# A change to a kernel

A Trainium2 kernel in raw Bass. Each change is traced through the code before it is run; then its result is given, and at the end why.

## The inputs

From the reference program:

~~~python
kernel_name = 'mk_perceiver_d1_seqx_r2_258c3a'
~~~

The reference program's inputs, by name, type and shape:

~~~text
x: float32 [16, 64, 512]
ctx_1024: float32 [16, 1601, 512]
mask_BxSxS2_ik1: int32 [16, 64, 1601]
L0_xattn_gamma: float32 [512]
L0_xattn_beta: float32 [512]
L0_attn_W_qkv: float32 [1536, 512]
L0_attn_W_out: float32 [512, 512]
L0_ffn_router_w: float32 [8, 512]
L0_ffn_expert_w1: float32 [8, 2048, 512]
L0_ffn_expert_w2: float32 [8, 512, 2048]
~~~

## The kernel

This version passes the check below. Parts that the changes do not touch are left out, as marked.

~~~python
from contextlib import ExitStack
import concourse.bass as bass
from concourse import mybir
ALU = mybir.AluOpType
ACT = mybir.ActivationFunctionType
AX = mybir.AxisListType
F32 = mybir.dt.float32
F32R = mybir.dt.float32r
I32 = mybir.dt.int32
P = 128
BATCH, SEQ, D = 16, 64, 512
T = 1601
TILES = BATCH * SEQ // P
KC = D // P
BLK = 512
CHUNKS = -(-T // P)
T_REST = T - (CHUNKS - 1) * P
NBLK = -(-T // BLK)
# ... lines 19 to 22 left out
TOP_K = 2
TOKENS = TILES * P
SLOTS = (TOP_K * TOKENS + EXPERTS * (P - 1)) // P
ROOM = TOKENS // P + 1
PLACES = EXPERTS * ROOM
ROW = 16
WIDTHS = (288, 320, 288, 272, 256, 248, 240, 240)
# ... lines 30 to 35 left out
UP_BANKS = 3
TURN = 7
# ... lines 38 to 44 left out
C_ID, C_TRI, C_ONE, C_ME, C_SPARE, C_EXP = 0, P, 2 * P, 3 * P, 3 * P + 1, 3 * P + 2
# ... lines 46 to 51 left out
RESTS = 3
LAST = TILES - 1
def fill_order():
# ... lines 55 to 57 left out
    for kind in ("xq", "rest0", "rest1", "qr"):
# ... lines 59 to 62 left out
    for kind in ("xq", "rest0", "rest1"):
        yield kind, 1, 0
    for r in range(1, TILES):
        for n in range(NBLK):
            yield "p", r - 1, n
        for kind, t in (("logit", r - 3), ("xn", r - 2), ("qr", r), ("rank", r - 3), ("g", r - 2), ("s", r - 2),
                        ("u", r - 2), ("pt", r - 2), ("out", r - 2), ("xq", r + 1), ("rest0", r + 1),
                        ("rest1", r + 1), ("xr", r - 2)):
            if 0 <= t < TILES:
                yield kind, t, 0
# ... lines 73 to 81 stand in the diff
def by_act(kind, t, n):
    if kind == "xn":
        return t != LAST
    return n % 2 == 0 if kind in ("wq", "wk", "m") else kind not in ("out", "qr", "logit", "rank", "pt")
ACTS = [by_act(kind, t, n) for kind, t, n in FILLS]
def filled_at(kind, t, n=0):
    return FILL[kind, t, n] + 1
def copied_at(kind, t, n=0):
    i = FILL[kind, t, n]
    return ACTS[i], ACTS[:i + 1].count(ACTS[i])
def bank_at(kind, t, n=0):
    return NBLK + FILL[kind, t, n] % BANKS
def bank_before(kind, t, n=0):
# ... lines 95 to 102 left out
        self.engine, self.semaphore, self.before, self.n = engine, semaphore, 0, 0
    def then_next(self, instruction):
        instruction.then_inc(self.semaphore, 1)
        self.n += 1
        self.engine.wait_ge(self.semaphore, self.before + self.n)
    def enter(self, turn, per_turn):
        self.start = self.before + self.n
        self.before, self.n, self.per_turn = turn * per_turn + self.start, 0, per_turn
    def leave(self, turns):
        assert self.n == self.per_turn, self.n
        self.before, self.n = self.start + turns * self.per_turn, 0
def tiles_in(width):
    return [(a, min(P, width - a)) for a in range(0, width, P)]
PER_CHUNK = [FC] * len(KINDS)
# ... lines 117 to 122 stand in the diff
class Window:
    def __init__(self, kind, turn=None):
        self.kind, self.turn, self.width = kind, turn, KINDS[kind]
        self.tiles = tiles_in(self.width)
        self.turned = self.width > 2 * P
        self.par, self.ring = kind % 2, kind % 4
    def at(self, per_window, k=0):
        base = sum(per_window[:self.kind]) + k
        return base if self.turn is None else self.turn * per_window[self.kind] + base
STATIC = [Window(kind) for kind in range(EXPERTS)]
# ... lines 133 to 138 left out
def yb_of(w, t):
    return (w.at(PER_TILE, t)) % 2 if w.turn is None else 0
def adds_before(w, half):
    if w.turn is None:
# ... lines 143 to 150 stand in the diff
    same = [v for v in STATIC[:w.kind] if not v.turned and (w.turned or v.par == w.par)]
    return same[-1].at(PER_TILE, len(same[-1].tiles)) if same else 0
def build(nc, x, ctx_in, ctx_turned, mask, gamma, beta, w_qkv, w_out, w_router, w1, w2, consts, acc):
    tokens_x = nc.dram_tensor("tokens_x", (TOKENS + P, D), F32, kind="Internal").ap()
    slots_m = nc.dram_tensor("slots_m", (PLACES * P, ROW), F32, kind="Internal").ap()
    with ExitStack() as stack:
        def sb(name, shape, dt=F32):
            return stack.enter_context(nc.sbuf_tensor(name, shape, dt))
        def sem(name):
            return stack.enter_context(nc.semaphore(name))
# ... lines 161 to 164 left out
        zeros = sb("zeros", [P, D])
        row_no = sb("row_no", [P, PLACES], I32)[:]
        with nc.sbuf_tensor("arena", [P, 45704], F32) as arena:
            pass
        with (nc.sbuf_tensor("before_raw", [P, 13312], F32), nc.sbuf_tensor("w_raw_a", [P, 6, WBLK], F32) as w_raw_a,
              nc.sbuf_tensor("w_raw_b", [P, 2, WBLK], F32) as w_raw_b):
            pass
        high_c = sb("high_c", [P, 2, WBLK], F32R)
        h_ring = sb("h_ring", [P, RING, 2, WIDEST], F32R)
# ... lines 174 to 195 left out
        ident = cst[:, C_ID:C_ID + P]
        before_me = cst[:, C_TRI:C_TRI + P]
        ones = cst[:, C_ONE:C_ONE + P]
# ... lines 199 to 206 left out
        xn = arena[:, 4096:4608]
# ... lines 208 to 210 left out
        xr = [arena[:, 6144 + i * D:6144 + (i + 1) * D] for i in range(2)]
        xrT = view(7168, KC, P)
# ... lines 213 to 227 left out
        xq = arena[:, 40064:40064 + D]
        att = arena[:, 40576:40576 + D]
        gam = arena[:, 41088:41088 + D]
# ... lines 231 to 236 stand in the diff
        w_raw = [w_raw_a[:, j, :] for j in range(6)] + [w_raw_b[:, j, :] for j in range(2)]
        w_low = [low_a[:, j, :] for j in range(6)] + [low_b[:, j, :] for j in range(2)]
# ... lines 239 to 246 left out
        at = [0]
        def rt(*dims):
            n = dims[0] * (dims[1] if len(dims) == 2 else 1)
            a = route[:, at[0]:at[0] + n]
            at[0] += n
            return a.rearrange("p (a b) -> p a b", a=dims[0]) if len(dims) == 2 else a
        logit, logit2, tmp, rank = rt(EXPERTS), rt(EXPERTS), rt(EXPERTS), rt(EXPERTS)
# ... lines 254 to 256 left out
        both = [rt(EXPERTS) for _ in range(2)]
        cum = [rt(EXPERTS) for _ in range(TILES + 1)]
# ... lines 259 to 263 left out
        ahead = [rt(3, ROW) for _ in range(4)]
        room_row, capacity = rt(EXPERTS), rt(EXPERTS)
        count, key, place = rt(EXPERTS), rt(EXPERTS), rt(EXPERTS)
        pairs, pairs2 = rt(EXPERTS, EXPERTS), rt(EXPERTS, EXPERTS)
        order_f, count_p, over, lots, base = (rt(EXPERTS) for _ in range(5))
        step_order, step_base, ends = rt(EXPERTS), rt(EXPERTS), rt(EXPERTS + 1)
        over_i, lots_i = rt(EXPERTS).bitcast(I32), rt(EXPERTS).bitcast(I32)
        order_i, row_i = rt(EXPERTS).bitcast(I32), rt(EXPERTS).bitcast(I32)
# ... lines 272 to 277 stand in the diff
        def bank(i, n=1):
            return ps[:, i * BLK:(i + n) * BLK]
        x_in, x1_in, x_rest_in, cst_in, gb_in = sem("x_in"), sem("x1_in"), sem("x_rest_in"), sem("cst_in"), sem("gb_in")
        wq_in, wk_in, wv_in, wo_in, rw_in = sem("wq_in"), sem("wk_in"), sem("wv_in"), sem("wo_in"), sem("rw_in")
        ctx_here = [sem(f"ctx_here{b}") for b in range(NBLK - 1)]
        ctx_last_here = [sem(f"ctx_last_here{b}") for b in range(NBLK - 1)]
        ctxT_here = [sem(f"ctxT_here{b}") for b in range(NBLK - 1)]
# ... lines 285 to 288 left out
        filled = sem("filled")
# ... lines 290 to 292 left out
        masked = sem("masked")
        negtop_ready = sem("negtop_ready")
        exp_done = sem("exp_done")
        pv_block = sem("pv_block")
# ... lines 297 to 303 stand in the diff
        top_ready = sem("top_ready")
        xn2_ready = sem("xn2_ready")
# ... lines 306 to 308 left out
        sent, acc_set = sem("sent"), sem("acc_set")
        count_done = sem("count_done")
        places_free = sem("places_free")
        x_out = [sem(f"x_out{i}") for i in range(2)]
# ... lines 313 to 318 stand in the diff
        x_turned, x_high_ready, x_ready = sem("x_turned"), sem("x_high_ready"), sem("x_ready")
        up_done, gelu_done = sem("up_done"), sem("gelu_done")
        h_high_ready, h_ready = sem("h_high_ready"), sem("h_ready")
# ... lines 322 to 332 left out
        def wait_past(eng, semaphore, value):
            if not isinstance(value, int) or value > 0:
                eng.wait_ge(semaphore, value)
        def tile_of(j):
            return res[:, j * D:(j + 1) * D]
        def runs(j):
            return 0 <= j < TILES
        def carry_waits(dve):
            dve.memset(small[:, 20:21], 0.0)
        def carry_pool_waits(pool, own, column=22):
# ... lines 343 to 347 left out
        def wait_copied(eng, kind, t, n=0):
# ... lines 349 to 351 left out
        def _(sp):
# ... lines 353 to 361 left out
            def load_rest(p):
                if p >= RESTS:
                    sp.wait_ge(pv_block, summed_at(p - RESTS, NBLK - 1))
# ... lines 365 to 377 left out
            def store_sum(t):
                act, count = copied_at("out", t)
                sp.wait_ge(copied[act], count)
                sp.dma_start(acc[t * P:(t + 1) * P, :], tile_of(t)).then_inc(acc_set, 16)
            def store_token(t):
                sp.wait_ge(xn2_ready, t + 1)
                sp.dma_start(tokens_x[t * P:(t + 1) * P, :], xr[t % 2]).then_inc(x_out[t % 2], 16)
# ... lines 385 to 393 left out
            sp.wait_ge(filled, filled_at("wk", 0, KC - 1))
            sp.dma_start(raw_v, w_qkv[:, 2 * WBLK:].rearrange("p (k h) -> p k h", k=KC)).then_inc(wv_in, 16)
            sp.dma_start(raw_out, w_out.rearrange("p (k h) -> p k h", k=KC)).then_inc(wo_in, 16)
            load_mask(1)
# ... lines 398 to 405 stand in the diff
                         x[2 * P:, :].rearrange("(t p) d -> p t d", p=P)).then_inc(x_rest_in, 16)
            load_rest(2)
            load_mask(2)
            sp.wait_ge(filled, filled_at("vo", 0, KC - 1))
            load_ctx(0, 1)
            load_ctx(0, 2)
            for r in range(1, TILES):
                if runs(r + 1):
# ... lines 414 to 421 stand in the diff
                        load_rest(r + 2)
                if r == LAST:
                    for blk in range(NBLK - 1):
# ... lines 425 to 439 stand in the diff
            sp.wait_ge(order_ready, 1)
            for w in STATIC[1:]:
                e = sp.value_load(order_i[0:1, w.kind:w.kind + 1], min_val=0, max_val=EXPERTS - 1)
                before = STATIC[w.kind - 1]
# ... lines 444 to 460 left out
        def _(pool):
            own = Steps(pool, p_own)
            def bounds(p):
# ... lines 464 to 467 left out
                pool.tensor_scalar(bound, mask_sb, 0, MASKED - LIMIT, ALU.is_equal, ALU.mult).then_inc(bound_ready, 1)
            def add_bias(j):
                pool.wait_ge(xq_ready, j + 1)
                carry_pool_waits(pool, own)
                pool.tensor_tensor(tile_of(j), tile_of(j), bet, ALU.add).then_inc(biased, 1)
            def places_kept(t):
                pool.wait_ge(sent, t * (16 * TOP_K))
                if t < LAST:
                    pool.tensor_tensor(small[:, 40 + t:41 + t], small[:, 21:22], small[:, 21:22], ALU.add
                                       ).then_inc(places_free, 1)
            def send(t):
                par = t % 2
                if 1 <= t < LAST:
                    places_kept(t)
                pool.wait_ge(gates_ready, t + 1)
                pool.wait_ge(pos_ready, t + 1)
                carry_pool_waits(pool, own)
                for n in range(TOP_K):
                    where = bass.IndirectOffsetOnAxis(ap=pos[par][:, n:n + 1], axis=0)
                    pool.indirect_dma_start(out=slots_m, out_offset=where, in_=meta[par][:, n, :], in_offset=None
                                            ).then_inc(sent, 16)
            pool.iota(row_no, pattern=[[1, PLACES]], base=0, channel_multiplier=PLACES).then_inc(row_counted, 1)
            own.then_next(pool.memset(small[:, 21:22], 0.0))
            for n in range(2):
                pool.memset(small[:, 24 + n:25 + n], 0.0).then_inc(places_free, 1)
            bounds(0)
# ... lines 494 to 522 stand in the diff
                for t, (a, m) in enumerate(w.tiles):
                    pool.wait_ge(y_ready, w.at(PER_TILE, t + 1))
                    carry_pool_waits(pool, own)
                    pool.indirect_dma_start(
                        out=acc, out_offset=bass.IndirectOffsetOnAxis(ap=ahead[w.ring][:, t, :].bitcast(I32)[0:m, 1:2],
                                                                      axis=0),
# ... lines 529 to 535 stand in the diff
                if w.kind == 2:
                    pool.wait_ge(acc_set, 16 * (TILES + 1))
                if w.kind >= 2:
                    add(STATIC[w.kind - 2])
            pool.wait_ge(more_ready, 1)
            more = in_use(pool)
            add(STATIC[-2])
# ... lines 543 to 557 left out
        def _(pe):
            att_ps = bank(NBLK - 1)
            def open_fill(kind, t, n=0):
                if (prev := bank_before(kind, t, n)) is not None:
                    act, count = prev
                    pe.wait_ge(copied[act], count)
                return bank(bank_at(kind, t, n))
            def turn_weights(kind, raw, hc):
                o = open_fill(kind, 0, hc)
                for k in range(KC):
                    mm = pe.transpose(o[:, k * P:(k + 1) * P], raw[:, k, hc * P:(hc + 1) * P], ident)
                mm.then_inc(filled, 1)
            def fold(kind, left, right):
                for m in range(KC):
                    o = open_fill(kind, 0, m)
                    for hc in range(KC):
                        mm = pe.matmul(o, left[:, hc, m * P:(m + 1) * P], right[:, hc, :],
                                       start=(hc == 0), stop=(hc == KC - 1))
                    mm.then_inc(filled, 1)
            def turn_rows(kind, t, rows):
                o = open_fill(kind, t)
                for k in range(KC):
                    mm = pe.transpose(o[:, k * P:(k + 1) * P], rows[:, k * P:(k + 1) * P], ident)
# ... lines 581 to 584 left out
            def turn_rest(p):
                pe.wait_ge(rest_here[p % RESTS], p // RESTS * 32 + 32)
                for b in range(2):
                    o = open_fill(f"rest{b}", p)
                    for k in range(KC):
                        mm = pe.transpose(o[:, k * P:k * P + T_REST], rest[p % RESTS][0:T_REST, b, k * P:(k + 1) * P],
                                          ident[0:T_REST, 0:T_REST])
                    mm.then_inc(filled, 1)
            def scores(p, blk):
# ... lines 594 to 598 left out
                for k in range(KC):
                    for b in range(2):
                        mm = pe.matmul(bank(blk)[64 * b:64 * b + 64, :], xqT[:, k, 64 * b:64 * b + 64],
                                       ctxT[blk][:, b, k, :], start=(k == 0), stop=(k == KC - 1))
                mm.then_inc(scored, 1)
            def rest_scores(p):
                wait_copied(pe, "rest1", p)
                o = open_fill("qr", p)
                for k in range(KC):
                    for b in range(2):
                        mm = pe.matmul(o[64 * b:64 * b + 64, 0:T_REST], xqT[:, k, 64 * b:64 * b + 64],
                                       ctxT_rest[:, b, k, :], start=(k == 0), stop=(k == KC - 1))
                mm.then_inc(filled, 1)
            def turn_prob(j):
                pe.wait_ge(exp_done, j + 1)
                for n, blk in enumerate(PV_ORDER):
                    o = open_fill("p", j, n)
                    for c in range(4 * blk, min(4 * blk + 4, CHUNKS)):
                        m = P if c < CHUNKS - 1 else T_REST
                        rows = prob_by_row[:, blk, c % 4, :] if blk < NBLK - 1 else prob[:, c * P:T]
                        mm = pe.transpose(o[0:m, (c % 4) * P:(c % 4 + 1) * P], rows, ident)
                    mm.then_inc(filled, 1)
            def sums(j, blk):
# ... lines 622 to 632 left out
                for c in chunks:
                    m = P if c < CHUNKS - 1 else T_REST
                    for b in range(2):
                        here = ctxb_last if j == LAST else ctxb
                        rows = here[blk][:, b, c % 4, :] if blk < NBLK - 1 else rest[j % RESTS][0:T_REST, b, :]
                        mm = pe.matmul(att_ps[64 * b:64 * b + 64, :], probT[0:m, c, 64 * b:64 * b + 64], rows,
# ... lines 639 to 644 left out
            def keys(t):
                wait_copied(pe, "xn", t)
                o = open_fill("g", t)
                for hc in range(KC):
                    for k in range(KC):
                        mm = pe.matmul(o[:, hc * P:(hc + 1) * P], scores_w[:, k, hc * P:(hc + 1) * P], xnT[:, k, :],
                                       start=(k == 0), stop=(k == KC - 1))
                mm.then_inc(filled, 1)
            def own_scores(t):
                wait_copied(pe, "g", t)
                o = open_fill("s", t)
                for k in range(KC):
                    for b in range(2):
                        q = slice(64 * b, 64 * b + 64)
                        mm = pe.matmul(o[q, q], gT[:, k, q], xnT[:, k, q], start=(k == 0), stop=(k == KC - 1))
                mm.then_inc(filled, 1)
            def values(t):
                wait_copied(pe, "xn", t)
                o = open_fill("u", t)
                for k in range(KC):
                    mm = pe.matmul(o, xnT[:, k, :], values_w[:, k, :], start=(k == 0), stop=(k == KC - 1))
                mm.then_inc(filled, 1)
            def turn_own_probs(t):
                wait_copied(pe, "s", t)
                o = open_fill("pt", t)
                pe.transpose(o[:, 0:P], pr, ident).then_inc(filled, 1)
            def weigh(t):
                wait_copied(pe, "pt", t)
                wait_copied(pe, "u", t)
                o = open_fill("out", t)
                pe.matmul(o, prT, uu, start=True, stop=True).then_inc(filled, 1)
            def turn_second(t):
                pe.wait_ge(xn2_ready, t + 1)
                turn_rows("xr", t, xr[t % 2])
            def router(t):
                wait_copied(pe, "xr", t)
                if t == 0:
                    pe.wait_ge(rw_in, 16)
                o = open_fill("logit", t)
                for k in range(KC):
                    mm = pe.matmul(o[:, 0:EXPERTS], xrT[:, k, :], rw_sb[:, k, :], start=(k == 0), stop=(k == KC - 1))
                mm.then_inc(filled, 1)
            def ranks(t):
# ... lines 688 to 698 stand in the diff
                turn_weights("wq", raw_q, hc)
            pe.wait_ge(wk_in, 16)
# ... lines 701 to 757 left out
            ranks(LAST - 2)
# ... lines 759 to 761 left out
            values(LAST - 1)
            turn_own_probs(LAST - 1)
# ... lines 764 to 792 stand in the diff
            def turn_y(w, t):
                a, m = w.tiles[t]
# ... lines 795 to 797 left out
                else:
                    pe.wait_ge(y_ready, w.at(PER_TILE, t))
                for d in range(KC):
                    mm = pe.transpose(bank(TURN)[0:m, d * P:(d + 1) * P], yT[:, d, a:a + m], ident)
                mm.then_inc(y_turned, 1)
            def up(w, c):
                f, q = divmod(c, 4)
# ... lines 805 to 811 stand in the diff
                    wait_past(pe, gelu_done, w.at(PER_CHUNK, 0))
                o = bank(c % UP_BANKS)[:, 0:w.width]
                high, low = xT_parts[w.par]
                for k in range(KC):
# ... lines 816 to 818 left out
                    mm = pe.matmul(o, w_low[2 * f][:, cols], high[:, k, 0:w.width], start=False, stop=(k == KC - 1))
                mm.then_inc(up_done, 1)
            def down(w, c):
# ... lines 822 to 825 left out
                if c == 0:
                    wait_past(pe, yT_by_act, w.at(PER_TURNED))
                    wait_past(pe, yT_by_dve, w.at(PER_TURNED))
                    wait_past(pe, y_ready, w.at(PER_TILE) if w.turn is not None else y_free(w))
# ... lines 830 to 832 left out
                if w.turned:
                    for d in range(KC):
# ... lines 835 to 838 left out
                        mm = pe.matmul(o, low[:, cols], h_high[:, 0:w.width], start=False, stop=final)
                else:
                    cols = slice(q * BLK, (q + 1) * BLK)
                    for t, (a, m) in enumerate(w.tiles):
                        o = bank(y_bank(w, t))[0:m, :]
                        pe.matmul(o, h_high[:, a:a + m], high[:, cols], start=first, stop=False)
                        pe.matmul(o, h_high[:, a:a + m], low[:, cols], start=False, stop=False)
                        mm = pe.matmul(o, h_low[:, a:a + m], high[:, cols], start=False, stop=final)
# ... lines 847 to 855 stand in the diff
                for c in range(FC):
                    up(w, c)
# ... lines 858 to 861 left out
                    if c in (3, 5, 7) and last and last.turned and (c - 3) // 2 < len(last.tiles):
                        turn_y(last, (c - 3) // 2)
                    if c in (9, 11, 13) and then and (c - 9) // 2 < len(then.tiles):
                        if c == 9 and last and last.turned:
                            pe.wait_ge(y_ready, last.at(PER_TILE, len(last.tiles)))
# ... lines 867 to 884 left out
        def _(act):
            def copy_fill(kind, t, dst, n=0, shown=None):
                act.wait_ge(filled, filled_at(kind, t, n))
                o = bank(bank_at(kind, t, n))
                act.copy(dst, shown(o) if shown else o).then_inc(copied[True], 1)
            def by_chunk(o):
# ... lines 891 to 919 left out
            def gate_exp(t):
                act.wait_ge(ratio_set, t + 1)
                nc.scalar.activation(ratio[t % 2], ratio[t % 2], ACT.Exp).then_inc(ratio_ready, 1)
# ... lines 923 to 961 left out
            for j in range(2):
                split_high(STATIC[0], j)
            copy_fill("xn", LAST - 1, xnT, shown=by_chunk)
            copy_fill("g", LAST - 1, gT, shown=by_chunk)
            own_exps(LAST - 1)
            copy_fill("u", LAST - 1, uu)
            act.wait_ge(pv_block, NBLK * TILES)
# ... lines 969 to 979 stand in the diff
                wait_past(act, h_ready, w.at(PER_CHUNK, c - 1))
                nc.scalar.activation(hid[:, c % 2, 0:w.width], bank(c % UP_BANKS)[:, 0:w.width], ACT.Gelu).then_inc(gelu_done, 1)
            def high_h(w, c):
                act.wait_ge(gelu_done, w.at(PER_CHUNK, c + 1))
                wait_past(act, down_done, w.at(PER_CHUNK, c - RING + 1))
# ... lines 985 to 992 stand in the diff
                wait_past(act, y_turned, w.at(PER_TURNED_TILE))
# ... lines 994 to 1001 stand in the diff
                for c in range(FC):
                    gelu(w, c)
# ... lines 1004 to 1006 left out
                    if (due := block_due(w.kind, c)):
                        split_high(STATIC[due[0]], due[1])
# ... lines 1009 to 1024 left out
        def _(dve):
# ... lines 1026 to 1048 left out
            def copy_fill(kind, n, dst):
                dve.wait_ge(filled, filled_at(kind, 0, n))
                dve.tensor_copy(dst, bank(bank_at(kind, 0, n))).then_inc(copied[False], 1)
            def queries(p):
                dve.wait_ge((x_in, x1_in, x_rest_in)[min(p, 2)], 16)
                if p >= 1:
                    dve.wait_ge(filled, filled_at("xq", p - 1))
                normalize(xq, tile_of(p)).then_inc(xq_ready, 1)
            def softmax(j):
                dve.wait_ge(bound_ready, j + 1)
                if j >= 1:
                    dve.wait_ge(filled, filled_at("p", j - 1, NBLK - 1))
                for a, b, blk in ((0, 2 * BLK, 1), (2 * BLK, 3 * BLK, 2)):
                    dve.wait_ge(scored, scored_at(j, blk))
                    dve.scalar_tensor_tensor(out=prob[:, a:b], in0=bound[:, a:b], scalar=LIMIT, in1=ps[:, a:b],
                                             op0=ALU.add, op1=ALU.min).then_inc(masked, 1)
                dve.wait_ge(filled, filled_at("qr", j))
# ... lines 1066 to 1068 left out
                dve.wait_ge(masked, j * 2 + 2)
                wait_copied(dve, "qr", j)
                own.then_next(dve.tensor_reduce(top, prob, AX.X, ALU.max))
                dve.tensor_scalar(negtop[:, j % 2:j % 2 + 1], top, -1.0, None, ALU.mult).then_inc(negtop_ready, 1)
            def attended(j):
                dve.wait_ge(exp_done, j + 1)
                own.then_next(dve.reciprocal(inv, rowsum[:, j % 2:j % 2 + 1]))
                dve.wait_ge(pv_block, j * NBLK + NBLK)
# ... lines 1077 to 1079 left out
                own.then_next(dve.tensor_tensor(rstd, rstd, inv, ALU.mult))
                dve.scalar_tensor_tensor(out=att, in0=bank(NBLK - 1), scalar=mv[:, 0:1], in1=gam,
                                         op0=ALU.subtract, op1=ALU.mult).then_inc(att_read, 1)
                dve.wait_ge(att_read, j + 1)
                dve.wait_ge(biased, j + 1)
                dve.scalar_tensor_tensor(out=tile_of(j), in0=att, scalar=rstd, in1=tile_of(j),
                                         op0=ALU.mult, op1=ALU.add).then_inc(res1, 1)
# ... lines 1087 to 1093 stand in the diff
            def tops(t):
                dve.wait_ge(filled, filled_at("s", t))
                o = bank(bank_at("s", t))
# ... lines 1097 to 1099 left out
                dve.tensor_scalar(own_negtop, own_top, -SCALE, None, ALU.mult).then_inc(top_ready, 1)
            def copy_pt(t):
                wait_copied(dve, "s", t)
                own.then_next(dve.reciprocal(own_inv, own_sum))
                dve.wait_ge(filled, filled_at("pt", t))
                dve.tensor_copy(prT, bank(bank_at("pt", t))[:, 0:P]).then_inc(copied[False], 1)
            def second_norm(t):
                dve.wait_ge(filled, filled_at("out", t))
                dve.scalar_tensor_tensor(out=tile_of(t), in0=bank(bank_at("out", t)), scalar=own_inv,
                                         in1=tile_of(t), op0=ALU.mult, op1=ALU.add).then_inc(copied[False], 1)
                wait_copied(dve, "out", t)
                if t >= 2:
                    dve.wait_ge(filled, filled_at("xr", t - 2))
                    dve.wait_ge(x_out[t % 2], t // 2 * 16)
                normalize(xr[t % 2], tile_of(t)).then_inc(xn2_ready, 1)
            def route_first(t):
                par = t % 2
                dve.wait_ge(filled, filled_at("logit", t))
                dve.tensor_copy(logit, bank(bank_at("logit", t))[:, 0:EXPERTS]).then_inc(copied[False], 1)
                wait_copied(dve, "logit", t)
                src = logit
                for n in range(TOP_K):
                    own.then_next(dve.tensor_reduce(best[:, n:n + 1], src, AX.X, ALU.max))
                    if n == 1:
                        dve.tensor_tensor(ratio[par], best[:, 1:2], best[:, 0:1], ALU.subtract).then_inc(ratio_set, 1)
                    own.then_next(dve.scalar_tensor_tensor(out=tmp, in0=src, scalar=best[:, n:n + 1], in1=expert_key,
                                                           op0=ALU.is_equal, op1=ALU.mult))
                    own.then_next(dve.tensor_reduce(low, tmp, AX.X, ALU.min))
                    own.then_next(dve.tensor_scalar(pick[par][n], tmp, low, None, ALU.is_equal))
                    if n == 0:
                        own.then_next(dve.scalar_tensor_tensor(out=logit2, in0=pick[par][0], scalar=-HUGE, in1=logit,
                                                               op0=ALU.mult, op1=ALU.add))
                        src = logit2
                own.then_next(dve.tensor_tensor(both[par], pick[par][0], pick[par][1], ALU.add))
                dve.tensor_tensor(cum[t + 1], cum[t], both[par], ALU.add).then_inc(picked, 1)
            def gates(t):
                par = t % 2
                dve.wait_ge(places_free, t + 1)
                own.then_next(dve.tensor_copy(meta_i[par][:, :, 1], token.to_broadcast([P, TOP_K])))
                own.then_next(dve.tensor_scalar(token, token, float(P), None, ALU.add))
                dve.wait_ge(ratio_ready, t + 1)
                own.then_next(dve.tensor_scalar(low, ratio[par], 1.0, None, ALU.add))
                own.then_next(dve.reciprocal(meta[par][:, 0, 0:1], low))
                dve.tensor_tensor(meta[par][:, 1, 0:1], ratio[par], meta[par][:, 0, 0:1], ALU.mult).then_inc(gates_ready, 1)
            def route_second(t):
                par = t % 2
                dve.wait_ge(filled, filled_at("rank", t))
                dve.tensor_tensor(rank, bank(bank_at("rank", t))[:, 0:EXPERTS], room_row, ALU.add).then_inc(copied[False], 1)
                wait_copied(dve, "rank", t)
                own.then_next(dve.tensor_tensor(ranked, picks[par],
# ... lines 1150 to 1155 stand in the diff
            queries(0)
            dve.memset(zeros[:], 0.0).then_inc(zero_set, 1)
            own.then_next(dve.memset(nobody, 0.0))
# ... lines 1159 to 1162 left out
            dve.tensor_scalar(nobody[:, :, 1].bitcast(I32), row_no, float(TOKENS), None, ALU.add
                              ).then_inc(zero_set, 1)
# ... lines 1165 to 1192 left out
            for j in range(2):
                split_low(STATIC[0], j)
            gates(LAST - 2)
            route_second(LAST - 2)
            attended(LAST)
            tops(LAST - 1)
            first_norm(LAST)
            copy_pt(LAST - 1)
# ... lines 1201 to 1216 stand in the diff
                                                   op0=ALU.mult, op1=ALU.subtract))
            own.then_next(dve.memset(key[:, 0:1], HUGE))
# ... lines 1219 to 1221 left out
            own.then_next(dve.tensor_reduce(place, pairs, AX.X, ALU.add))
# ... lines 1223 to 1228 left out
            dve.tensor_scalar(row_i, order_f, float(ROOM * P), None, ALU.mult).then_inc(order_ready, 1)
# ... lines 1230 to 1251 left out
            def count_places():
# ... lines 1253 to 1257 left out
                own.then_next(dve.scalar_tensor_tensor(out=more_f, in0=taken, scalar=float(P), in1=more_f,
                                                       op0=ALU.mult, op1=ALU.add))
                dve.tensor_scalar(more_at, more_f, base[:, 0:1], float((PLACES - 1) * P), ALU.add, ALU.min
                                  ).then_inc(more_ready, 1)
            def low_h(w, c):
                dve.wait_ge(h_high_ready, w.at(PER_CHUNK, c + 1))
                dve.tensor_tensor(h_ring[:, c % RING, 1, 0:w.width], hid[:, c % 2, 0:w.width],
# ... lines 1265 to 1272 stand in the diff
                wait_past(dve, y_turned, w.at(PER_TURNED_TILE))
                for d in range(2, KC):
                    dve.tensor_copy(yT[:, d, 0:w.width], bank(UP_BANKS + d)[:, 0:w.width]).then_inc(yT_by_dve, 1)
            def gate(w, t):
                a, m = w.tiles[t]
# ... lines 1278 to 1280 left out
                else:
# ... lines 1282 to 1285 left out
                    y = bank(y_bank(w, t))[0:m, :]
                dve.wait_ge(m_here, w.at(PER_WINDOW, 1) * 16)
                if w.turn is None:
                    wait_past(dve, added[yb_of(w, t)], w.at(PER_TILE, t) // 2 * 16)
# ... lines 1290 to 1303 stand in the diff
                        if last.turned:
                            keep_y(last)
                        else:
                            for t in range(len(last.tiles)):
                                gate(last, t)
                    if (due := block_due(w.kind, c)):
                        split_low(STATIC[due[0]], due[1])
# ... lines 1311 to 1366 left out
~~~

## The check

Each version is built for the chip and then run in the instruction-level simulator with its race detector on. The run must end, and the outputs must be finite and agree with the reference within bounds. A version can fail by a data race, a semaphore race, a deadlock, NaN or inf, wrong values, a read of memory that it has not written, or a refusal by the build. The simulator fills memory that was never written with NaN and refuses most reads of bytes that still belong to an earlier tile.

## Change 1, to the kernel above

~~~diff
--- before.py
+++ after.py
@@ -73,9 +73,9 @@
     for n in range(NBLK):
         yield "p", LAST, n
     for kind, t in (("logit", LAST - 2), ("xn", LAST - 1), ("rank", LAST - 2), ("g", LAST - 1), ("s", LAST - 1),
-                    ("u", LAST - 1), ("pt", LAST - 1), ("xn", LAST), ("out", LAST - 1), ("g", LAST), ("s", LAST),
-                    ("u", LAST), ("pt", LAST), ("xr", LAST - 1), ("out", LAST), ("logit", LAST - 1),
-                    ("xr", LAST), ("rank", LAST - 1), ("logit", LAST), ("rank", LAST)):
+                    ("u", LAST - 1), ("pt", LAST - 1), ("xn", LAST), ("out", LAST - 1), ("g", LAST),
+                    ("xr", LAST - 1), ("s", LAST), ("logit", LAST - 1), ("u", LAST), ("pt", LAST),
+                    ("rank", LAST - 1), ("out", LAST), ("xr", LAST), ("logit", LAST), ("rank", LAST)):
         yield kind, t, 0
 FILLS = list(fill_order())
 FILL = {key: i for i, key in enumerate(FILLS)}
@@ -117,6 +117,7 @@
 PER_BLOCK = [WB] * len(KINDS)
 PER_WINDOW = [1] * len(KINDS)
 PER_TILE = [len(tiles_in(width)) for width in KINDS]
+PER_X = [KC] + PER_TILE[1:]
 PER_THIRD = [[int(len(tiles_in(width)) > t) for width in KINDS] for t in range(3)]
 PER_TURNED = [2 * int(width > 2 * P) for width in KINDS]
 PER_TURNED_TILE = [len(tiles_in(width)) * int(width > 2 * P) for width in KINDS]
@@ -143,8 +144,6 @@
         return (w.at(PER_TILE) + 1 - half) // 2
     return STATIC_ADDS[half] + (w.turn if half == 0 else 0)
 STATIC_ADDS = [(sum(PER_TILE[:EXPERTS]) + 1 - half) // 2 for half in range(2)]
-def turn_bank(w, t):
-    return TURN if w.kind or t == 0 else UP_BANKS + t - 1
 def y_bank(w, t):
     return UP_BANKS + 2 * w.par + t
 def y_free(w):
@@ -231,6 +230,9 @@
         bet = arena[:, 41600:41600 + D]
         ctxT_rest = view(42112, 2, KC, T_REST)
         rest = [view(42632 + i * 2 * D, 2, D) for i in range(RESTS)]
+        hot = [arena[:, 42632 + i * WIDTHS[0]:42632 + (i + 1) * WIDTHS[0]] for i in range(2)]
+        place_no = arena[:, 45000:45000 + WIDTHS[0]]
+        place_no_i = arena[:, 45000 + WIDTHS[0]:45000 + 2 * WIDTHS[0]].bitcast(I32)
         yb = [yb_space[:, i * D:(i + 1) * D] for i in range(2)]
         xg = [rows_space[:, t, :] for t in range(3)]
         xT_parts = [[xT[:, par, part, :].rearrange("p (k t) -> p k t", k=KC) for part in range(2)] for par in range(2)]
@@ -272,6 +274,7 @@
         past, weighed = rt(MORE, EXPERTS), rt(MORE, EXPERTS)
         taken, more_f = rt(MORE), rt(MORE)
         used = rt(1).bitcast(I32)
+        hot_place = rt(1)
         more_e, more_at = rt(MORE).bitcast(I32), rt(MORE).bitcast(I32)
         assert at[0] <= 1400
         ps = stack.enter_context(nc.psum_tensor("ps", [P, 8 * BLK], F32))
@@ -297,7 +300,7 @@
         att_read = sem("att_read")
         res1 = sem("res1")
         row_counted = sem("row_counted")
-        zero_set, zero_out = sem("zero_set"), sem("zero_out")
+        zero_set, zero_out, spare_out = sem("zero_set"), sem("zero_out"), sem("spare_out")
         biased = sem("biased")
         pr_clear = sem("pr_clear")
         xn_ready = sem("xn_ready")
@@ -313,6 +316,7 @@
         order_ready, more_ready = sem("order_ready"), sem("more_ready")
         row_steps = sem("row_steps")
         m_here = sem("m_here")
+        places_listed, early_here, hot_ready = sem("places_listed"), sem("early_here"), sem("hot_ready")
         x_here = [sem(f"x_here{t}") for t in range(3)]
         raw_here = [sem(f"raw_here{j}") for j in range(WB)]
         w_high_ready, w_ready = sem("w_high_ready"), sem("w_ready")
@@ -398,8 +402,6 @@
             load_turned(1, 0)
             sp.wait_ge(zero_set, 2)
             sp.dma_start(slots_m.rearrange("(p s) d -> p s d", p=P), nobody).then_inc(zero_out, 16)
-            sp.dma_start(tokens_x[TOKENS:TOKENS + P, :], zeros[:]).then_inc(zero_out, 16)
-            sp.dma_start(acc[TOKENS:TOKENS + P, :], zeros[:]).then_inc(acc_set, 16)
             load_turned(1, 1)
             load_turned(1, 2)
             sp.dma_start(res[:, 2 * D:].rearrange("p (t d) -> p t d", d=D),
@@ -414,8 +416,6 @@
                     for blk in range(NBLK - 1):
                         load_turned(r + 1, blk)
                 for blk in range(NBLK - 1):
-                    if r < LAST and blk == NBLK - 2 and runs(r - 2):
-                        store_sum(r - 2)
                     load_ctx(r, blk)
                     if blk == 0 and runs(r + 2):
                         load_mask(r + 2)
@@ -425,15 +425,19 @@
                         sp.wait_ge(pv_block, summed_at(LAST - 1, blk))
                         load_block(sp, 0, 2 * blk)
                         load_block(sp, 0, 2 * blk + 1)
-                    store_sum(r - 2)
                 if runs(r - 2):
                     store_token(r - 2)
             sp.wait_ge(pv_block, summed_at(LAST, 0))
             for j in range(6, WB):
                 load_block(sp, 0, j)
+            sp.dma_start(tokens_x[TOKENS:TOKENS + P, :], zeros[:]).then_inc(spare_out, 16)
+            sp.dma_start(acc[TOKENS:TOKENS + P, :], zeros[:]).then_inc(acc_set, 16)
+            for t in range(LAST - 1):
+                store_sum(t)
             for t in (LAST - 1, LAST):
+                store_token(t)
                 store_sum(t)
-                store_token(t)
+            sp.wait_ge(spare_out, 16)
             sp.wait_ge(acc_set, 16 * (TILES + 1))
             for par in range(2):
                 sp.wait_ge(x_out[par], 16 * (TILES // 2))
@@ -494,29 +498,43 @@
             pool.wait_ge(gb_in, 32)
             add_bias(0)
             bounds(1)
-            pool.wait_ge(zero_out, 32)
+            pool.wait_ge(zero_out, 16)
             for r in range(1, TILES):
                 add_bias(r)
                 if runs(r + 1):
                     bounds(r + 1)
                 if runs(r - 3):
                     send(r - 3)
-            for t in range(LAST - 2, TILES):
-                send(t)
-            places_kept(TILES)
             rows = Steps(pool, row_steps)
-            def fetch(w, row):
+            def table(w, row, ring, here):
                 n = len(w.tiles)
-                pool.dma_start(ahead[w.ring][:, 0:n, :], slots_m[bass.ds(row, n * P), :].rearrange("(t p) d -> p t d", p=P)
-                               ).then_inc(m_here, 16)
-                wait_past(pool, x_turned, w.at(PER_TILE))
-                pool.wait_ge(m_here, w.at(PER_WINDOW, 1) * 16)
+                pool.dma_start(ahead[ring][:, 0:n, :], slots_m[bass.ds(row, n * P), :].rearrange("(t p) d -> p t d", p=P)
+                               ).then_inc(here, 16)
+            def gather(w, ring):
                 for t, (a, m) in enumerate(w.tiles):
                     carry_pool_waits(pool, rows, 27)
                     pool.indirect_dma_start(
                         out=xg[t][0:m, :], out_offset=None, in_=tokens_x,
-                        in_offset=bass.IndirectOffsetOnAxis(ap=ahead[w.ring][:, t, :].bitcast(I32)[0:m, 1:2], axis=0)
+                        in_offset=bass.IndirectOffsetOnAxis(ap=ahead[ring][:, t, :].bitcast(I32)[0:m, 1:2], axis=0)
                     ).then_inc(x_here[t], 16)
+            def fetch(w, row):
+                table(w, row, w.ring, m_here)
+                pool.wait_ge(x_turned, w.at(PER_X))
+                pool.wait_ge(m_here, w.at(PER_WINDOW, 1) * 16)
+                gather(w, w.ring)
+            send(LAST - 2)
+            pool.iota(place_no_i, pattern=[[1, WIDTHS[0]]], base=1, channel_multiplier=0).then_inc(places_listed, 1)
+            pool.wait_ge(sent, (LAST - 1) * 16 * TOP_K)
+            table(STATIC[0], 0, 3, early_here)
+            pool.wait_ge(pv_block, NBLK * TILES)
+            for par in range(2):
+                pool.wait_ge(x_out[par], 16 * (TILES // 2 - 1))
+            pool.wait_ge(spare_out, 16)
+            pool.wait_ge(early_here, 16)
+            gather(STATIC[0], 3)
+            for t in range(LAST - 1, TILES):
+                send(t)
+            places_kept(TILES)
             def add(w):
                 for half in range(2):
                     wait_past(pool, added[half], adds_before(w, half) * 16)
@@ -529,7 +547,7 @@
                         in_=yb[yb_of(w, t)][0:m, :], in_offset=None, compute_op=ALU.add).then_inc(added[yb_of(w, t)], 16)
             for par in range(2):
                 pool.wait_ge(x_out[par], 16 * (TILES // 2))
-            fetch(STATIC[0], 0)
+            table(STATIC[0], 0, STATIC[0].ring, m_here)
             pool.wait_ge(order_ready, 1)
             for w in STATIC[1:]:
                 fetch(w, pool.value_load(row_i[0:1, w.kind:w.kind + 1], min_val=0, max_val=(EXPERTS - 1) * ROOM * P))
@@ -688,11 +706,27 @@
                 par = t % 2
                 pe.wait_ge(picked, t + 1)
                 o = open_fill("rank", t)[:, 0:EXPERTS]
-                pe.matmul(o, before_me, both[par], start=True, stop=False)
-                pe.matmul(o, ones, cum[t], start=False, stop=True).then_inc(filled, 1)
-            def keep_busy(n):
+                pe.matmul(o, ones, cum[t], start=True, stop=False)
+                pe.matmul(o, before_me, both[par], start=False, stop=True).then_inc(filled, 1)
+            def first_rows():
+                pe.wait_ge(masked, 2 * TILES)
+                pe.wait_ge(att_read, TILES)
+                w = STATIC[0]
+                for t, (a, m) in enumerate(w.tiles):
+                    pe.wait_ge(x_here[t], w.at(PER_THIRD[t], 1) * 16)
+                    for k in range(KC):
+                        pe.matmul(bank(k)[:, a:a + m], xg[t][0:m, k * P:(k + 1) * P], ident[0:m, 0:m],
+                                  start=(t == 0), stop=False)
+            def hot_rows(t):
+                pe.wait_ge(hot_ready, t - LAST + 2)
+                for k in range(KC):
+                    mm = pe.matmul(bank(k)[:, 0:WIDTHS[0]], xr[t % 2][:, k * P:(k + 1) * P], hot[t % 2],
+                                   start=False, stop=(t == LAST))
+                    if t == LAST:
+                        mm.then_inc(x_turned, 1)
+            def keep_busy(n, o):
                 for _ in range(n):
-                    pe.transpose(bank(0)[:, 0:P], ident, ident)
+                    pe.transpose(o[:, 0:P], ident, ident)
             pe.wait_ge(cst_in, 16)
             pe.wait_ge(wq_in, 16)
             for hc in range(KC):
@@ -764,29 +798,30 @@
             turn_first(LAST)
             weigh(LAST - 1)
             keys(LAST)
+            turn_second(LAST - 1)
             own_scores(LAST)
+            router(LAST - 1)
             values(LAST)
             turn_own_probs(LAST)
-            turn_second(LAST - 1)
+            ranks(LAST - 1)
             weigh(LAST)
-            router(LAST - 1)
-            keep_busy(22)
+            first_rows()
+            hot_rows(LAST - 1)
             turn_second(LAST)
-            keep_busy(12)
-            ranks(LAST - 1)
+            keep_busy(4, open_fill("logit", LAST))
             router(LAST)
-            keep_busy(18)
+            keep_busy(18, open_fill("rank", LAST))
             ranks(LAST)
+            hot_rows(LAST)
             for kind, t, n in FILLS[-BANKS:]:
                 wait_copied(pe, kind, t, n)
             pe.matmul(bank(6)[:, 0:EXPERTS], ones, cum[TILES], start=True, stop=True).then_inc(count_done, 1)
-            keep_busy(72)
+            keep_busy(6, bank(TURN))
             def turn_x(w, t):
                 a, m = w.tiles[t]
                 pe.wait_ge(x_here[t], w.at(PER_THIRD[t], 1) * 16)
-                if w.kind:
-                    pe.wait_ge(x_ready, w.at(PER_TILE, t))
-                o = bank(turn_bank(w, t))
+                pe.wait_ge(x_ready, w.at(PER_X, t))
+                o = bank(TURN)
                 for k in range(KC):
                     mm = pe.transpose(o[:, k * P:k * P + m], xg[t][0:m, k * P:(k + 1) * P], ident[0:m, 0:m])
                 mm.then_inc(x_turned, 1)
@@ -805,7 +840,7 @@
                 if q == 0:
                     pe.wait_ge(w_ready, w.at(PER_BLOCK, 2 * f + 1))
                 if c == 0:
-                    pe.wait_ge(x_ready, w.at(PER_TILE, len(w.tiles)))
+                    pe.wait_ge(x_ready, w.at(PER_X, PER_X[w.kind]))
                 if c >= UP_BANKS:
                     pe.wait_ge(gelu_done, w.at(PER_CHUNK, c - UP_BANKS + 1))
                 else:
@@ -847,9 +882,6 @@
                         if final and w.kind == EXPERTS - 1 and t == 0:
                             mm.then_inc(first_tile_done, 1)
                 mm.then_inc(down_done, 1)
-            for t in range(len(STATIC[0].tiles)):
-                turn_x(STATIC[0], t)
-                keep_busy(4)
             for w in STATIC:
                 last = STATIC[w.kind - 1] if w.kind else None
                 then = STATIC[w.kind + 1] if w.kind + 1 < EXPERTS else None
@@ -969,11 +1001,12 @@
             for j in range(2, 4):
                 split_high(STATIC[0], j)
             copy_fill("g", LAST, gT, shown=by_chunk)
+            copy_fill("xr", LAST - 1, xrT, shown=by_chunk)
             own_exps(LAST)
+            gate_exp(LAST - 1)
             copy_fill("u", LAST, uu)
-            copy_fill("xr", LAST - 1, xrT, shown=by_chunk)
+            act.wait_ge(filled, filled_at("logit", LAST - 1))
             copy_fill("xr", LAST, xrT, shown=by_chunk)
-            gate_exp(LAST - 1)
             gate_exp(LAST)
             def gelu(w, c):
                 act.wait_ge(up_done, w.at(PER_CHUNK, c + 1))
@@ -985,8 +1018,8 @@
                 act.copy(h_ring[:, c % RING, 0, 0:w.width], hid[:, c % 2, 0:w.width]).then_inc(h_high_ready, 1)
             def high_x(w, t):
                 a, m = w.tiles[t]
-                act.wait_ge(x_turned, w.at(PER_TILE, t + 1))
-                act.copy(xT_parts[w.par][0][:, :, a:a + m], bank(turn_bank(w, t)).rearrange("p (k t) -> p k t", k=KC)[:, :, 0:m]
+                act.wait_ge(x_turned, w.at(PER_X, t + 1))
+                act.copy(xT_parts[w.par][0][:, :, a:a + m], bank(TURN).rearrange("p (k t) -> p k t", k=KC)[:, :, 0:m]
                          ).then_inc(x_high_ready, 1)
             def keep_y(w):
                 act.wait_ge(down_done, w.at(PER_CHUNK, FC))
@@ -994,8 +1027,9 @@
                 for d in range(2):
                     act.copy(yT[:, d, 0:w.width], bank(UP_BANKS + d)[:, 0:w.width]).then_inc(yT_by_act, 1)
             nc.scalar.activation(small[:, 26:27], half, ACT.Gelu)
-            for t in range(len(STATIC[0].tiles)):
-                high_x(STATIC[0], t)
+            for k in range(KC):
+                act.wait_ge(x_turned, k + 1)
+                act.copy(xT_parts[0][0][:, k, 0:WIDTHS[0]], bank(k)[:, 0:WIDTHS[0]]).then_inc(x_high_ready, 1)
             for w in STATIC:
                 last = STATIC[w.kind - 1] if w.kind else None
                 then = STATIC[w.kind + 1] if w.kind + 1 < EXPERTS else None
@@ -1087,7 +1121,7 @@
             def first_norm(t):
                 dve.wait_ge(res1, t + 1)
                 if t == 0:
-                    dve.wait_ge(zero_out, 32)
+                    dve.wait_ge(zero_out, 16)
                 if t >= 1:
                     dve.wait_ge(filled, filled_at("xn", t - 1))
                 normalize(xn, tile_of(t)).then_inc(xn_ready, 1)
@@ -1150,6 +1184,12 @@
                                                 rank.unsqueeze(1).to_broadcast([P, TOP_K, EXPERTS]), ALU.mult))
                 own.then_next(dve.tensor_reduce(posf, ranked, AX.X, ALU.add))
                 dve.tensor_copy(pos[par], posf).then_inc(pos_ready, 1)
+            def hot_places(t):
+                par = t % 2
+                dve.wait_ge(filled, filled_at("rank", t))
+                own.then_next(dve.scalar_tensor_tensor(out=hot_place, in0=bank(bank_at("rank", t))[:, 0:1], scalar=1.0,
+                                                       in1=both[par][:, 0:1], op0=ALU.add, op1=ALU.mult))
+                dve.tensor_scalar(hot[par], place_no, hot_place, None, ALU.is_equal).then_inc(hot_ready, 1)
             def split_low(w, j):
                 dve.wait_ge(w_high_ready, w.at(PER_BLOCK, j + 1))
                 dve.tensor_tensor(w_low[j], w_raw[j], w_high[j].bitcast(F32), ALU.subtract).then_inc(w_ready, 1)
@@ -1201,16 +1241,24 @@
             dve.wait_ge(filled, filled_at("xn", LAST))
             dve.tensor_copy(xnT, bank(bank_at("xn", LAST)).rearrange("p (k t) -> p k t", k=KC)).then_inc(copied[False], 1)
             second_norm(LAST - 1)
+            dve.wait_ge(places_listed, 1)
+            own.then_next(dve.tensor_copy(place_no, place_no_i))
             tops(LAST)
+            route_first(LAST - 1)
+            copy_pt(LAST)
+            gates(LAST - 1)
+            hot_places(LAST - 1)
+            route_second(LAST - 1)
+            second_norm(LAST)
             split_low(STATIC[0], 2)
-            copy_pt(LAST)
-            second_norm(LAST)
-            route_first(LAST - 1)
-            gates(LAST - 1)
-            route_second(LAST - 1)
             route_first(LAST)
+            hot_places(LAST)
+            route_second(LAST)
             gates(LAST)
-            route_second(LAST)
+            for k in range(KC):
+                dve.wait_ge(x_high_ready, k + 1)
+                dve.tensor_tensor(xT_parts[0][1][:, k, 0:WIDTHS[0]], bank(k)[:, 0:WIDTHS[0]],
+                                  xT_parts[0][0][:, k, 0:WIDTHS[0]].bitcast(F32), ALU.subtract).then_inc(x_ready, 1)
             dve.wait_ge(count_done, 1)
             own.then_next(dve.tensor_copy(count, bank(6)[:, 0:EXPERTS]))
             own.then_next(dve.scalar_tensor_tensor(out=key, in0=count, scalar=float(EXPERTS), in1=expert_key,
@@ -1265,8 +1313,8 @@
                                   h_ring[:, c % RING, 0, 0:w.width].bitcast(F32), ALU.subtract).then_inc(h_ready, 1)
             def low_x(w, t):
                 a, m = w.tiles[t]
-                dve.wait_ge(x_high_ready, w.at(PER_TILE, t + 1))
-                dve.tensor_tensor(xT_parts[w.par][1][:, :, a:a + m], bank(turn_bank(w, t)).rearrange("p (k t) -> p k t", k=KC)[:, :, 0:m],
+                dve.wait_ge(x_high_ready, w.at(PER_X, t + 1))
+                dve.tensor_tensor(xT_parts[w.par][1][:, :, a:a + m], bank(TURN).rearrange("p (k t) -> p k t", k=KC)[:, :, 0:m],
                                   xT_parts[w.par][0][:, :, a:a + m].bitcast(F32), ALU.subtract).then_inc(x_ready, 1)
             def keep_y(w):
                 dve.wait_ge(down_done, w.at(PER_CHUNK, FC))
@@ -1290,14 +1338,13 @@
                 else:
                     dve.wait_ge(added[0], adds_before(w, 0) * 16)
                 dve.tensor_scalar(yb[yb_of(w, t)][0:m, :], y, ahead[w.ring][0:m, t, 0:1], None, ALU.mult).then_inc(y_ready, 1)
-            split_low(STATIC[0], 3)
-            for t in range(len(STATIC[0].tiles)):
-                low_x(STATIC[0], t)
             for w in STATIC:
                 last = STATIC[w.kind - 1] if w.kind else None
                 then = STATIC[w.kind + 1] if w.kind + 1 < EXPERTS else None
                 for c in range(FC):
                     low_h(w, c)
+                    if w.kind == 0 and c == 1:
+                        split_low(w, 3)
                     if w.kind == 0 and c in COUNT_AT:
                         (count_lots, count_steps, count_places)[COUNT_AT.index(c)]()
                     if c == 1 and last:
~~~

### Trace

1. Hunks in order.
 - Tail of `fill_order`: `xr`, `logit`, `rank` of LAST-1 move earlier, in among `s`, `u`, `pt`, `out` of LAST.
 - `PER_X` gives window 0 four x counts. `turn_bank` goes.
 - `hot` (words 42632 to 43208), `place_no` and `place_no_i` (45000 to 45576) lie over `rest`. `hot_place` and four semaphores are new.
 - SP: spare rows and all `store_sum` calls come after the loop.
 - Pool: early table into ring 3, early gather, then `send(LAST-1)` and `send(LAST)`.
 - PE: `first_rows` and `hot_rows` on banks 0-3; `keep_busy` takes a bank.
 - ACT: `xr` copies and `gate_exp` move; window 0 is copied by chunk.
 - DVE: `hot_places`, reordered tail, `split_low(w, 3)` at c == 1.

2. Fill order against the queues. Here LAST is 7, and NBLK = 4 leaves banks 4-7 for fills. The list is pt6, xn7, out6, g7, xr6, s7, logit6, u7, pt7, rank6, out7, xr7, logit7, rank7. PE issues weigh(6), keys(7), turn_second(6), own_scores(7), router(6), values(7), turn_own_probs(7), ranks(6), weigh(7), turn_second(7), router(7), ranks(7): identical. ACT copies g7, xr6, s7, u7, xr7; DVE copies out6, logit6, pt7, rank6, out7, logit7, rank7. Both subsequences agree with `by_act`, so every `copied` count names its own copy.

3. Can this tail deadlock? With four fill banks, s7 waits for xn7, logit6 for out6, u7 for g7, pt7 for xr6, rank6 for s7, out7 for logit6, xr7 for u7, logit7 for pt7, rank7 for rank6. Each awaited copy sits before a need for the waiting fill. ACT's `gate_exp(LAST - 1)` needs `ratio_set` 7 from route_first(6), which needs xr6, already copied. No cycle here.

4. Pool against DVE. gates(6) needs `places_free` 7: two initial memsets plus `places_kept` 1 to 5, the last inside send(5). Pool then waits for `sent` 192, `pv_block` 32, `x_out` 48 twice and `spare_out`. SP issues tokens 0-5 and the spare rows without any printed wait on Pool's later work. gates(7) needs 8, given at send(6), after the gather. Of Pool's work, first_rows on PE waits only for that gather. This chain ends.

5. `x_out` at 48 as a count: could token 6 or 7's store supply part of it? second_norm(6) waits for `x_out[t % 2]` at 48 before xr[0] is rewritten, and `store_token(6)` waits for `xn2_ready` 7. Parity 1 is the same for token 7. The 48 is therefore only the first three stores, all sixteen parts.

6. `route_second(LAST)` now precedes `gates(LAST)`, whose `places_free` wait formerly guarded `pos[1]`, read by send(5)'s DMAs. Is the write unguarded? Route_second follows logit7. Router(7) follows `first_rows` on PE, which waits for `x_here`; Pool issued that gather only after `pool.wait_ge(sent, (LAST - 1) * 16 * TOP_K)`, 192. So both DMAs of send(5) have finished. `meta[1]` is still written behind `places_free` 8.

7. Overlays on `rest`. `place_no_i` is in rest[2] (44680 to 45704), last used by p = 5. Pool writes it after send(5)'s `pos_ready`, which descends from attended(5) and `pv_block` 24. `hot` is in rest[0], last used by p = 6; DVE writes it after attended(7), which waits for `pv_block` 32. Iota is followed by `places_listed`, the DVE conversion by `own.then_next`, and only then `hot`.

8. PSUM of `first_rows`. `masked` 16 frees banks 0-2, `att_read` 8 frees bank 3. Tiles are (0,128), (128,128), (256,32). The start at t = 0 clears the written bits of the bank; the Trainium skill says a later matmul without it overwrites where the bit is clear and adds where set. Columns 128-287 are thus overwritten, and `hot_rows` then adds over all 288. The stale bank contents do not enter. `keep_busy` no longer writes bank 0: it uses open fill banks, then bank 7 after all fill copies.

9. Values. The early table holds slots from tiles 0-5, and unfilled slots name spare rows, zeroed by `spare_out`. `hot` is one where 1+j equals (rank+1)*both for expert 0; unpicked tokens give 0, which matches no place. The sum is the same row set as the full gather. `hot_places(t)` reads the rank bank before `route_second(t)` releases it, with one PSUM and one SBUF tensor input, which DVE allows.

10. x handover. PE raises `x_turned` per bank k; ACT copies bank k while PE writes k+1; DVE subtracts after `x_high_ready` k+1. Banks differ at each overlap. `x_ready` reaches 4; window 1 starts at `at(PER_X)` = 4, and `up(0, 0)` waits for 4 before it takes bank 0. Bank 6 is read for `count` before DVE produces any `h_ready`, so `down` cannot overwrite it first.

11. `m_here`: table 0 no longer has its own wait before table 1 is issued. Could `gate` of window 0 pass at 16 on mixed increments? Pool waits for 32 in fetch(1) before gathering window 1. DVE's low_x of window 1 depends on that gather through `x_here` and PE, and gate(0) runs under `last` in window 1. Both tables have landed by then. Ring 3 is first reloaded by fetch(3), after `x_turned` proved the first gather done.

12. `split_low(w, 3)` at c == 1: up at c = 4 asks `w_ready` 3, already given by blocks 0-2. `block_due` is left out, so block 4's turn is not visible.

13. `xg` and `xT` are written earlier than before, and ACT writes `xT` while PE may still read `xr[1]` and SP may still store it. The placement of `xT` and `rows_space` is in left-out lines; no overlap is shown.

14. SP removals: `acc_set` still totals nine increments of 16, and `zero_out` now has one, matching both waits of 16.

15. Weighing: no printed line leads to a fault. The riskiest new access is the unguarded-looking `pos[1]` write, closed by the `sent` 192 wait through `first_rows`. The remaining doubt is the unseen overlay of `xT` and `rows_space`. The change is expected to pass.

Verdict before the run: it passes the check (chance of passing: 70 in 100).

### Result

The version failed with a data race.

~~~text
RaceCondition: Single-core race (core 0)
WRITE(h_ring) without proper synchronization with prior op READ(arena) that updates x_out0 to 64, but this WRITE only waited on x_out0 >= 48. The prior op is SDMA packets on HWDGE queue of SP (qSPDynamicHW) engines 0,1,2,3,4,5,6,7,8,9,10,11,12,13,14,15 (#149 on engine 0).
Prior Instruction I-275 :  SP DMACopy wait:S[xn2_ready]>=7 out=[dt.float32@tokens_x_set+393216:[[512, 128], [1, 512]]] in=[dt.float32@arena_set+6144:[[45704, 128], [1, 512]]] queue=qSPDynamicHW mode=Copy oob_is_err=True cce_op=AluOpType.bypass single_packet=False ant_dge_precooked=True  update:S[x_out0]+=16
Current Instruction I-6706 : ACT TensorCopy wait:S[gelu_done]>=4 out=[dt.float32r@h_ring_set+1920:[[2560, 128], [1, 288]]] in=[dt.float32@hid_set+320:[[640, 128], [1, 288]]]  update:S[h_high_ready]++1
~~~

## Trying a fix

I-275, reading tokens row 768, is `store_token(6)`: it reads `xr[0]`, arena words 6144 to 6655, and takes `x_out0` to 64. I-6706 is `high_h` of window 0, c = 3, writing `h_ring` at 1920, slot 3. `high_c` and `h_ring` reuse the arena's start, likely 4096 words on, which puts the write over `xr[0]`. Formerly `fetch(STATIC[0], 0)` followed both `x_out` waits at 64, so window 0 inherited them. The early gather waits only for 48. Window 0's hidden stage needs `store_token(6)` complete; ACT can supply that after its x copies, here by waiting for both stores, keeping the early gather, and DVE follows through `h_high_ready`. The same lost `fetch` also held `m_here` at 16 before table 1; `gate` of window 0 counts 16, so that wait returns on Pool.

~~~diff
--- before.py
+++ after.py
@@ -549,4 +549,5 @@
                 pool.wait_ge(x_out[par], 16 * (TILES // 2))
             table(STATIC[0], 0, STATIC[0].ring, m_here)
+            pool.wait_ge(m_here, 16)
             pool.wait_ge(order_ready, 1)
             for w in STATIC[1:]:
@@ -1031,4 +1032,6 @@
                 act.wait_ge(x_turned, k + 1)
                 act.copy(xT_parts[0][0][:, k, 0:WIDTHS[0]], bank(k)[:, 0:WIDTHS[0]]).then_inc(x_high_ready, 1)
+            for par in range(2):
+                act.wait_ge(x_out[par], 16 * (TILES // 2))
             for w in STATIC:
                 last = STATIC[w.kind - 1] if w.kind else None
~~~

ACT now passes 64 on both parities before any window's `gelu` or `high_h`, so writes to `hid`, `h_ring` and later `yT` follow the stores. SP's last stores need only `xn2_ready` and the `copied` counts of the tail, all issued before this wait, so no cycle appears. Pool's `m_here` wait needs only its own table. The remaining risk is another reused region in left-out lines that lost its order too and shows only later. Chance of passing: 77 in 100.

The patched version passed the check.

The run confirms that ACT's wait cures the race, and the patch leaves the early gather where it was; it was not run on a chip. I-275 is not "reading tokens row 768": it writes there. The 4096-word offset is a guess at left-out lines. ACT gives up overlap with both last stores, though no printed line shows a need for `x_out[1]`. Pool's `m_here` wait gives up the overlap of two table loads. It orders table 1's increments after those that `gate` of window 0 counts; by the chain in step 11 both tables had landed before that `gate` ran, and no run shows that the wait is needed.

## Why change 1 failed

The case turns on which wait stood upstream of window 0. Before the change, Pool's waits for 64 reached ACT's first `h_ring` write through `x_here`, the turn, `up` and `gelu`. The early gather skips them.

A chip could be harmed. The Trainium skill's DMA page makes the full increment the only sign that a DMA is done, so the store could send hidden values as token rows; not run.

The trace in hindsight. Step 13 is where it went wrong. It noticed that "SP may still store it", but looked only at `xT` and `rows_space`, and closed with "no overlap is shown". `h_ring = sb("h_ring", [P, RING, 2, WIDEST], F32R)` is printed after the arena's `pass`, and no step asked what it lies over. Step 5 checked that 48 cannot be met by token 6's parts, which is right, but did not ask what 48 no longer proves. Step 15's "no printed line leads to a fault" was therefore false, and its remaining doubt named the wrong buffers.

Listing what had stood behind the two waits for 64 before `fetch(STATIC[0], 0)`, and looking for each item on the new path from `first_rows` through `hot_rows`, `up` and `gelu`, would have shown the missing wait.

To carry over. When work is moved ahead of a semaphore wait or its wait is given a lower count, list every later access that had been ordered after a DMA by the old wait, including writes to buffers that reuse a closed allocation's words. Check that another path still orders each conflicting access after that DMA, and add a wait only where none does.
